# A change to a kernel

A Trainium2 kernel in Tile for eight cores. Each change is traced through the code before it is run; then its result is given, and at the end why.

## The reference

~~~python
import numpy as np
import jax
import jax.numpy as jnp
def _softmax(x, axis=-1):
    return jax.nn.softmax(x, axis=axis)
def _gelu(x):
    return jax.nn.gelu(x, approximate=True)
def _silu(x):
    return jax.nn.silu(x)
def _sigmoid(x):
    return jax.nn.sigmoid(x)
def _layernorm(x, axis=-1, eps=1e-05):
    m = jnp.mean(x, axis=axis, keepdims=True)
    v = jnp.var(x, axis=axis, keepdims=True)
    return (x - m) / jnp.sqrt(v + eps)
def _scatter_add(tgt, idx, src, axis=0):
    return tgt.at[idx].add(src)
def _segment_sum(src, seg, n):
    return jax.ops.segment_sum(src, seg, n)
kernel_name = 'mk_xattn_seq_d1_seqx_r2_2a8985'
def setup_float32(seed: int=0):
    np.random.seed(seed)
    _w = jnp.asarray
    def _rec_inputs():
        import jax
        import jax.numpy as jnp
        _rk = jax.random.key(0)
        x = -0.000125 + 0.9999 * jax.random.normal(jax.random.fold_in(_rk, 1), (8, 1024, 1024), jnp.float32)
        _lenS = 1024 - jax.random.randint(jax.random.fold_in(_rk, 7), (8,), 0, max(1, 1024 // 4) + 1, jnp.int32)
        _lenS2 = 64 - jax.random.randint(jax.random.fold_in(_rk, 8), (8,), 0, max(1, 64 // 4) + 1, jnp.int32)
        _ctx_1024P = jax.random.normal(jax.random.fold_in(_rk, 11), (8, 16, 512), jnp.float32)
        _ctx_1024c = jax.random.dirichlet(jax.random.fold_in(_rk, 511), 0.3 * jnp.ones((16,), jnp.float32), (8, 64))
        _ctx_1024t = jnp.einsum('bsk,bkd->bsd', _ctx_1024c, _ctx_1024P)
        _ctx_1024t = _ctx_1024t * jax.lax.rsqrt(jnp.mean(jnp.square(_ctx_1024t)) + 1e-12) * 0.953939
        ctx_1024 = 4.13588e-05 + 0.999923 * (_ctx_1024t + 0.3 * jax.random.normal(jax.random.fold_in(_rk, 611), (8, 64, 512), jnp.float32))
        return (x, ctx_1024)
    x, ctx_1024 = _rec_inputs()
    def _L0_xattn_setup():
        import jax, jax.numpy as jnp
        import numpy as np
        EPS = 1e-06
        def _rmsnorm(x, w):
            var = jnp.mean(jnp.square(x), axis=-1, keepdims=True)
            return x * jax.lax.rsqrt(var + EPS) * w
        key = jax.random.key(0)
        ks = jax.random.split(key, 6)
        B, N, M = (4, 2048, 1024)
        d_model, memory_dim = (1024, 512)
        hidden_states = jax.random.normal(ks[0], (B, N, d_model), dtype=jnp.float32)
        memory = jax.random.normal(ks[1], (B, M, memory_dim), dtype=jnp.float32)
        W_mem = jax.random.normal(ks[2], (d_model, memory_dim), dtype=jnp.float32) / np.sqrt(memory_dim)
        W_gate = jax.random.normal(ks[3], (d_model, 2 * d_model), dtype=jnp.float32) / np.sqrt(2 * d_model)
        b_gate = jax.random.normal(ks[4], (d_model,), dtype=jnp.float32) * 0.01
        norm_w = jnp.ones((d_model,), dtype=jnp.float32)
        return {'hidden_states': hidden_states, 'memory': memory, 'W_mem': W_mem, 'W_gate': W_gate, 'b_gate': b_gate, 'norm_w': norm_w}
    _L0_xattn_all = _L0_xattn_setup()
    _L0_xattn_in = {k: v for k, v in _L0_xattn_all.items() if k in ('W_mem', 'W_gate', 'b_gate', 'norm_w')}
    del _L0_xattn_all
    return {'x': x, 'ctx_1024': ctx_1024, 'L0_xattn_W_mem': _L0_xattn_in['W_mem'], 'L0_xattn_W_gate': _L0_xattn_in['W_gate'], 'L0_xattn_b_gate': _L0_xattn_in['b_gate'], 'L0_xattn_norm_w': _L0_xattn_in['norm_w']}
def reference_float32(x, ctx_1024, L0_xattn_W_mem, L0_xattn_W_gate, L0_xattn_b_gate, L0_xattn_norm_w):
    import jax
    import jax.numpy as jnp
    def _L0_xattn_ref(hidden_states, memory, W_mem, W_gate, b_gate, norm_w):
        import jax, jax.numpy as jnp
        import numpy as np
        EPS = 1e-06
        def _rmsnorm(x, w):
            var = jnp.mean(jnp.square(x), axis=-1, keepdims=True)
            return x * jax.lax.rsqrt(var + EPS) * w
        D = hidden_states.shape[-1]
        memory_proj = jnp.einsum('bme,de->bmd', memory, W_mem)
        scores = jnp.einsum('bnd,bmd->bnm', hidden_states, memory_proj) / jnp.sqrt(jnp.float32(D))
        attn = jax.nn.softmax(scores, axis=-1)
        memory_context = jnp.einsum('bnm,bmd->bnd', attn, memory_proj)
        gate_input = jnp.concatenate([hidden_states, memory_context], axis=-1)
        gate = jax.nn.sigmoid(jnp.einsum('bnf,df->bnd', gate_input, W_gate) + b_gate)
        fused = hidden_states + gate * memory_context
        return _rmsnorm(fused, norm_w)
    x = _L0_xattn_ref(x, ctx_1024, L0_xattn_W_mem, L0_xattn_W_gate, L0_xattn_b_gate, L0_xattn_norm_w)
    return x
def setup_inputs():
    return {k: jnp.asarray(v).astype(jnp.bfloat16) for k, v in setup_float32(0).items()}
def reference(**inputs):
    out = reference_float32(**{k: v.astype(jnp.float32) for k, v in inputs.items()})
    return jax.tree.map(lambda v: v.astype(jnp.bfloat16), out)
~~~

## The kernel

This version passes the check below.

~~~python
import concourse.bass as bass
from concourse import masks, mybir
from concourse.libnrt import get_dma_mask_from_physical, logical_to_physical_core_id
ALL = ("core_a", "core_b", "hbm")
BF = mybir.dt.bfloat16
F32 = mybir.dt.float32
I32 = mybir.dt.int32
ET = mybir.EngineType
AF = mybir.ActivationFunctionType
ALU = mybir.AluOpType
AX = mybir.AxisListType
EPS = 1e-6
CUT = 512
ORDER = (1, 2, 4, 5, 6, 3, 7)
GROUPS = (((1,), (2,), (4,), (5,), (6,), (3,), (7,)), ((1,), (2, 4), (5, 6), (3,), (7,)))
MW_ROWS = (slice(0, 64), slice(64, 128))
MP_ROWS = (slice(64, 128), slice(0, 64))
def input_shard_spec():
    return {
        "x": (ALL, None, None),
        "ctx_1024": ("core_a", None, None),
        "L0_xattn_W_mem": (("core_b", "hbm"), None),
        "L0_xattn_W_gate": ("hbm", None),
        "L0_xattn_b_gate": ("hbm",),
    }
def _peers(arm):
    base = arm.logical - arm.logical % 8
    found = []
    for q in range(8):
        phys = logical_to_physical_core_id(base + q, arm.node_id_4)
        found.append((q, phys, get_dma_mask_from_physical(arm.pa.phys, phys)))
    return found
def _split_masks(peers, n):
    return {q: ((1 << n) - 1) << (n * i) for i, (q, _, _) in enumerate(peers)}
def _single_masks(peers):
    taken = 0
    masks_of = {}
    for q, _, mask in sorted(peers, key=lambda p: bin(p[2]).count("1")):
        free = mask & ~taken
        masks_of[q] = free & -free
        taken |= masks_of[q]
    return [masks_of[q] for q, _, _ in peers]
def _halve(mask):
    bits = [1 << b for b in range(16) if mask >> b & 1]
    return sum(bits[::2]), sum(bits[1::2])
def kernel(tc, ins, outs):
    nc = tc.nc
    x, ctx = ins["x"], ins["ctx_1024"]
    w_mem, w_gate = ins["L0_xattn_W_mem"], ins["L0_xattn_W_gate"]
    b_gate, norm_w = ins["L0_xattn_b_gate"], ins["L0_xattn_norm_w"]
    out = outs[0]
    with (
        tc.sbuf_pool(name="keep", bufs=1) as keep,
        tc.sbuf_pool(name="work", bufs=2) as work,
        tc.psum_pool(name="psum", bufs=1) as psum,
    ):
        def tile(shape, name, dt=BF):
            return keep.tile(shape, dt, name=name)
        lands = [[tile([128, 1024], f"land{t}_{r}") for r in range(1, 8)] for t in range(8)]
        w1t = [tile([128, 4, 8, 128], f"w1t{g}") for g in range(2)]
        mp_own = tile([128, 2, 256], "mp_own")
        mp_far = tile([128, 6, 256], "mp_far")
        mwmp = tile([128, 1024], "mwmp")
        ident = tile([128, 128], "ident")
        warm = tile([128, 128], "warm")
        wms = tile([128, 2, 512], "wms")
        cx = tile([128, 2, 512], "cx")
        w2 = tile([128, 2, 1024], "w2")
        xs = [tile([128, 1024], f"x{t}") for t in range(2)]
        w1 = [keep.tile([128, 1024], BF, tag="ld", bufs=8, name=f"w1_{k}") for k in range(4)]
        bb = tile([128, 256], "bb")
        wb = tile([128, 1024], "wb")
        w2t = tile([128, 8, 256], "w2t")
        wms_t = tile([128, 4, 256], "wms_t")
        cx_t = tile([128, 4, 256], "cx_t")
        power_of = tile([128, 1], "power_of", F32)
        mp_o = tile([128, 8, 64], "mp_o")
        word = tile([128, 1], "word")
        said = tile([128, 1], "said")
        heard = [tile([128, 1], f"heard{k}") for k in range(5)]
        mp_p = tile([128, 4, 2, 64], "mp_p")
        p_mw = tile([64, 4, 256], "p_mw")
        def bank(tag, shape, dt, name):
            return psum.tile(shape, dt, tag=tag, bufs={"g": 4, "mc": 2}.get(tag, 1), name=name)
        with tc.manual_schedule(), tc.collective(
            replica_groups=[list(range(8))],
            shared_outs=[mp_far[:], mwmp[:], w1t[1][:]] + [h[:] for h in heard] + [l[:] for ls in lands for l in ls],
            sems=4 + len(GROUPS[0]) + 2 * len(GROUPS[1]),
        ) as cc:
            def exchange(width, n, dst, src, sem, alone=False):
                for arm in tc.SwitchCoreId([ET.Pool], n=128):
                    me = arm.logical % 8
                    first = me // width * width
                    peers = _peers(arm)[first:first + width]
                    if alone:
                        peers = [p for p in peers if p[0] != me]
                    own = _split_masks(peers, n)
                    cc.remote_dma_fused([
                        bass.RemoteDMATransfer(
                            dma_engine_mask=own[q],
                            src=src(q, me),
                            dst=bass.Dst(dst(me, q), rid=arm.pa.rid, pnc=phys % 8, write_sem=sem.sem),
                        )
                        for q, phys, _ in peers
                    ])
                cc.wait_inc(sem, n * (width - alone), acquire=[dst(0, 0) if width == 2 else dst(None, 0)])
            def share_w1(c):
                cols = slice(2 * c, 2 * c + 2)
                exchange(2, 16, lambda me, q: w1t[1][:, cols], lambda q, me: w1t[0][:, cols], cc.sems[2 + c], alone=True)
            def transposes(pt, src, n, base=0):
                for f in range(n):
                    nc.tensor.transpose(pt[:, f, :], src[:, (base + f) * 128:(base + f + 1) * 128], ident[:])
            nc.vector.memset(warm[:], 0.0)
            masks.make_identity(nc, ident[:])
            nc.gpsimd.memset(power_of[:], -0.5)
            cxr = ctx[:, :, :].rearrange("b m e -> (b m) e").rearrange("(j p) e -> p j e", p=128)
            wmr = w_mem[:, :].rearrange("(c p) e -> p c e", p=128)
            nc.sync.dma_start(out=cx[:, 0, :], in_=cxr[:, 0, :])
            nc.scalar.dma_start(out=cx[:, 1, :], in_=cxr[:, 1, :])
            nc.sync.dma_start(out=wms[:, 0, :], in_=wmr[:, 0, :])
            nc.scalar.dma_start(out=wms[:, 1, :], in_=wmr[:, 1, :])
            nc.scalar.dma_start(out=xs[0][:], in_=x[0, 0:128, :])
            def load_w1(k):
                nc.sync.dma_start(out=w1[k][:], in_=w_gate[k * 128:(k + 1) * 128, 0:1024])
            load_w1(0)
            load_w1(1)
            def load_w2(engine, ds):
                pid = engine.partition_id()
                hi, lo = (pid >> 1) & 1, pid & 1
                slot = engine.snap(hi * 256)
                starts = [engine.snap(1024 + (1 - hi if d & 2 else hi) * 512 + (1 - lo if d & 1 else lo) * 256) for d in ds]
                for d, cols in zip(ds, starts):
                    engine.dma_start(out=w2[:, :, 256 * d:256 * d + 256], in_=w_gate[bass.ds(slot, 256), bass.ds(cols, 256)].rearrange("(c p) d -> p c d", p=128))
                return pid, slot
            _, slot = load_w2(nc.sync, (0, 1, 2))
            pid, _ = load_w2(nc.scalar, (3,))
            mine = nc.scalar.snap((pid & 1) * 512)
            other = nc.scalar.snap(512 - (pid & 1) * 512)
            pid = nc.vector.partition_id()
            col0 = nc.vector.snap((pid & 3) * 64)
            half0 = nc.vector.snap((pid & 1) * 512)
            half1 = nc.vector.snap(512 - (pid & 1) * 512)
            hi, lo = (pid >> 1) & 1, pid & 1
            chunks = [nc.vector.snap(a * 4 + b * 2) for a in (hi, 1 - hi) for b in (lo, 1 - lo)]
            block0 = nc.vector.snap((pid & 1) * 4)
            block1 = nc.vector.snap(4 - (pid & 1) * 4)
            def spin(n):
                pw = bank("sc", [128, 128], F32, "pw")
                for _ in range(n):
                    nc.tensor.matmul(pw[:], warm[:], warm[:], start=True, stop=True)
            spin(19)
            for c in range(2):
                pt = bank("g", [128, 4, 128], BF, "pt")
                transposes(pt, cx[:, c, :], 4)
                nc.vector.tensor_copy(cx_t[:, :, c * 128:(c + 1) * 128], pt[:])
            for c in range(2):
                pt = bank("mc", [128, 4, 128], BF, "pt")
                transposes(pt, wms[:, c, :], 4)
                nc.vector.tensor_scalar(wms_t[:, :, c * 128:(c + 1) * 128], pt[:], 0.5, None, ALU.mult)
            for c in range(2):
                pm = bank("g", [128, 256], F32, "pm")
                for e in range(4):
                    nc.tensor.matmul(pm[:], wms_t[:, e, c * 128:(c + 1) * 128], cx_t[:, e, :], start=(e == 0), stop=(e == 3))
                (nc.vector.tensor_copy, nc.scalar.copy)[c](mp_own[:, c, :], pm[:])
            def place_of(me, q):
                if me is None:
                    return mp_far[:]
                d = (me ^ q) & 3
                return mp_far[:, 2 * d - 2:2 * d, :]
            exchange(4, 4, place_of, lambda q, me: mp_own[:], cc.sems[0], alone=True)
            def turn_w1(k):
                pt = bank("mc" if k == 1 else "g", [128, 8, 128], BF, "pt")
                transposes(pt, w1[k], 8)
                (nc.vector.tensor_copy if k % 2 else nc.scalar.copy)(w1t[0][:, k, :, :], pt[:])
            turn_w1(0)
            nc.gpsimd.memset(bb[:, 0:1], 0.0)
            nc.sync.dma_start(out=bb[:], in_=b_gate[bass.ds(slot, 256)].partition_broadcast(128))
            for k in range(2, 4):
                nc.gpsimd.memset(w1[k][:, 0:1], 0.0)
                load_w1(k)
            def take(t, pt):
                xt = work.tile([128, 8, 128], BF, name="xt")
                (nc.scalar.copy if t else nc.vector.tensor_copy)(xt[:], pt[:])
                return xt
            def transpose_x(t):
                pt = bank("tr", [128, 8, 128], BF, "pt")
                transposes(pt, xs[t], 8)
                return take(t, pt)
            xt = transpose_x(0)
            turn_w1(1)
            share_w1(0)
            def load_x(t):
                if t > 1:
                    xs.append(keep.tile([128, 1024], BF, tag="ld", bufs=8, name=f"x{t}"))
                nc.gpsimd.memset(xs[t][:, 0:1], 0.0)
                nc.sync.dma_start(out=xs[t][:], in_=x[0, t * 128:(t + 1) * 128, :])
            load_x(1)
            load_x(2)
            def scores(xt):
                ps = bank("sc", [128, 64], F32, "ps")
                for f in range(8):
                    nc.tensor.matmul(ps[:], xt[:, f, :], mp_o[:, f, :], start=(f == 0), stop=(f == 7))
                return ps
            def peak(ps):
                nm = work.tile([128, 1], F32, name="nm")
                nc.vector.tensor_reduce(nm[:], ps[:], AX.X, ALU.max, negate=True)
                return nm
            def power(ps, nm):
                pe = work.tile([128, 64], F32, name="pe")
                sm = work.tile([128, 1], F32, name="sm")
                nc.scalar.activation(pe[:], ps[:], AF.Exp, bias=nm[:], accum_out=sm[:])
                return pe, sm
            def invert(sm):
                rs = work.tile([128, 1], F32, name="rs")
                nc.vector.reciprocal(rs[:], sm[:])
                return rs
            def share(pe, rs, first=False):
                at = work.tile([128, 2, 64], BF, name="at")
                twice = pe[:].unsqueeze(1).to_broadcast([128, 2, 64])
                if first:
                    nc.vector.tensor_scalar(at[:], twice, rs[:], None, ALU.mult)
                else:
                    nc.scalar.mul(at[:], twice, rs[:])
                return at
            def turn(at):
                pa = bank("sc", [128, 128], BF, "pa")
                nc.tensor.transpose(pa[:], at[:].rearrange("p a b -> p (a b)"), ident[:])
                return pa
            def settle(pa):
                att = work.tile([128, 128], BF, name="att")
                nc.vector.tensor_copy(att[:], pa[:])
                return att
            def gate(pg, xt, h, fs):
                for f in fs:
                    nc.tensor.matmul(pg[:], xt[:, f, :], w1t[h][:, :, f, :], start=(f == 0), stop=False)
            def contexts(t, pgs, att):
                pcs = [bank("mc", [128, 512], F32, "pc") for _ in range(2)]
                pts = [bank(tag, [128, 8, 64], BF, "pt") for tag in ("tr", "g")] if t < 6 else None
                def apply(rows, h, out, start):
                    nc.tensor.matmul(out, att[rows, :], mwmp[rows, 512 * h:512 * h + 512], start=start, stop=True)
                def half(i):
                    if pts is not None:
                        rows = MW_ROWS[i]
                        for f in range(8):
                            nc.tensor.transpose(pts[i][:, f, :], xs[t + 2][rows, f * 128:(f + 1) * 128], ident[rows, rows])
                for h in range(2):
                    apply(MW_ROWS[h], h, pgs[h][:].rearrange("p a b -> p (a b)"), False)
                for h in range(2):
                    apply(MP_ROWS[h], h, pcs[h][:], True)
                    half(h)
                return pcs, pts
            def fuse(t, pgs, pcs, ps, nxt, pts):
                fu = work.tile([128, 1024], BF, name="fu")
                u = work.tile([128, 1024], BF, name="u")
                sq = work.tile([128, 1024], BF, name="sq", bufs=1)
                ssq = work.tile([128, 2], F32, name="ssq")
                fw = work.tile([128, 1024], BF, name="fw")
                v = work.tile([128, 1], F32, name="v")
                rstd = work.tile([128, 1], F32, name="rstd")
                ths, at = [], None
                for h in range(2):
                    th = work.tile([128, 512], BF, name="th")
                    nc.scalar.activation(th[:], pgs[h][:].rearrange("p a b -> p (a b)"), AF.Tanh, scale=0.5)
                    ths.append(th)
                if pts is not None:
                    nc.scalar.copy(nxt[:, :, MW_ROWS[1]], pts[1][:])
                for h in range(2):
                    nc.vector.scalar_tensor_tensor(u[:, 512 * h:512 * h + 512], ths[h][:], 1.0, pcs[h][:], ALU.add, ALU.mult)
                lo, hi = slice(0, CUT), slice(CUT, 1024)
                nc.vector.tensor_tensor(fu[:, 0:512], u[:, 0:512], xs[t][:, bass.ds(half0, 512)], ALU.add)
                nc.gpsimd.tensor_tensor(fw[:, 0:512], fu[:, 0:512], wb[:, 0:512], ALU.mult)
                nc.vector.tensor_tensor(fu[:, 512:1024], u[:, 512:1024], xs[t][:, bass.ds(half1, 512)], ALU.add)
                nc.scalar.activation(sq[:, lo], fu[:, lo], AF.Square, scale=1.0 / 32.0, accum_out=ssq[:, 0:1])
                if ps is not None:
                    pe, sm = power(ps, peak(ps))
                nc.vector.scalar_tensor_tensor(sq[:, hi], fu[:, hi], 1.0 / 1024.0, fu[:, hi], ALU.mult, ALU.mult, accum_out=ssq[:, 1:2])
                if ps is not None:
                    at = share(pe, invert(sm))
                nc.vector.tensor_scalar(v[:], ssq[:, 0:1], ssq[:, 1:2], EPS, ALU.add, ALU.add)
                nc.gpsimd.tensor_tensor(rstd[:], v[:], power_of[:], ALU.pow)
                nc.vector.tensor_tensor(fw[:, 512:1024], fu[:, 512:1024], wb[:, 512:1024], ALU.mult)
                return fw, rstd, at
            def group_of(t, q):
                return next(g for g in GROUPS[t > 0] if q in g)
            def sem_of(t, q):
                place = GROUPS[t > 0].index(group_of(t, q))
                return cc.sems[4 + sum(len(GROUPS[k > 0]) for k in range(t % 3)) + place]
            def call(t):
                told = heard[t]
                for arm in tc.SwitchCoreId([ET.Pool], n=128):
                    if arm.logical % 8 == 0:
                        peers = _peers(arm)
                        nc.gpsimd.memset(lands[t][6][:, 0:1], 0.0)
                        nc.gpsimd.tensor_copy(word[:], lands[t][6][:, 0:1])
                        cc.remote_dma_fused([
                            bass.RemoteDMATransfer(
                                dma_engine_mask=m, src=word[:],
                                dst=bass.Dst(told[:], rid=arm.pa.rid, pnc=phys % 8, write_sem=cc.sems[t % 3].sem),
                            )
                            for (q, phys, _), m in zip(peers, _single_masks(peers))
                        ])
                cc.wait_inc(cc.sems[t % 3], 1, acquire=[told[:]])
            def finish(t, fw, rstd):
                ot = work.tile([128, 1024], BF, name="ot", bufs=3)
                nc.vector.tensor_scalar(ot[:], fw[:], rstd[:], None, ALU.mult)
                rows = slice(t * 128, (t + 1) * 128)
                for arm in tc.SwitchCoreId([ET.Pool, ET.SP], n=128):
                    peers = _peers(arm)
                    me = arm.logical % 8
                    root = peers[0][1]
                    if me == 0:
                        nc.sync.dma_start(out=out[0, rows, :], in_=ot[:])
                        for q in ORDER:
                            group = group_of(t, q)
                            if q == group[0]:
                                n = sum(bin(get_dma_mask_from_physical(peers[p][1], root)).count("1") for p in group)
                                cc.wait_inc(sem_of(t, q), n, acquire=[lands[t][p - 1][:] for p in group])
                            nc.sync.dma_start(out=out[q, rows, :], in_=lands[t][q - 1][:])
                    else:
                        sem = sem_of(t, me)
                        if me % 2:
                            masks_of = _halve(peers[0][2])
                            cc.remote_dma_fused([
                                bass.RemoteDMATransfer(
                                    dma_engine_mask=masks_of[h],
                                    src=ot[:, 512 * h:512 * h + 512],
                                    dst=bass.Dst(lands[t][me - 1][:, 512 - 512 * h:1024 - 512 * h], rid=arm.pa.rid, pnc=root % 8, write_sem=sem.sem),
                                )
                                for h in range(2)
                            ])
                        else:
                            cc.remote_dma(
                                lands[t][me - 1][:], ot[:], remote_sem=sem,
                                pid=root % 8, routing_id=arm.pa.rid, dma_engine_mask=peers[0][2],
                            )
            def pair():
                return [bank("g", [128, 4, 128], F32, "pg") for _ in range(2)]
            def gate_part(pg, xt, h, i):
                for f in range(8):
                    nc.tensor.matmul(pg[:, 2 * i:2 * i + 2, :], xt[:, f, :], w1t[h][:, 2 * i:2 * i + 2, f, :], start=(f == 0 and i == 0), stop=False)
            def turn_w2(i):
                pt = bank("tr" if i else "g", [128, 4, 2, 128], BF, "pt")
                for f in range(4):
                    for c in range(2):
                        nc.tensor.transpose(pt[:, f, c, :], w2[:, c, (4 * i + f) * 128:(4 * i + f + 1) * 128], ident[:])
                (nc.scalar.copy, nc.vector.tensor_copy)[i](w2t[:, 4 * i:4 * i + 4, :], pt[:].rearrange("p f c n -> p f (c n)"))
            turn_w2(0)
            pgs = pair()
            for f in range(8):
                nc.tensor.matmul(pgs[0][:, 0, :], xt[:, f, :], w1t[0][:, 0, f, :], start=(f == 0), stop=False)
            turn_w2(1)
            for f in range(8):
                nc.tensor.matmul(pgs[0][:, 1, :], xt[:, f, :], w1t[0][:, 1, f, :], start=False, stop=False)
            for d, chunk in enumerate(chunks):
                src = mp_far[:, 2 * d - 2:2 * d, :] if d else mp_own[:]
                nc.vector.tensor_scalar(mp_o[:, bass.ds(chunk, 2), :], src[:, :, bass.ds(col0, 64)], 1.0 / 16.0, None, ALU.mult)
            for i, block in enumerate((block1, block0)):
                nc.vector.tensor_scalar(mp_p[:, :, i, :], mp_o[:, bass.ds(block, 4), :], 16.0, None, ALU.mult)
            def memory_part(pm, j, fs):
                for f in fs:
                    src = mp_far[:, f - 2, :] if f > 1 else mp_own[:, f, :]
                    nc.tensor.matmul(pm[:], src[:, j * 128:(j + 1) * 128], w2t[:, f, :], start=(f == 0), stop=(f == 7))
                if f == 7:
                    for i in range(2):
                        s = slice(64 * i, 64 * i + 64)
                        nc.vector.scalar_tensor_tensor(p_mw[:, 2 * j + i, :], pm[s, :], 2.0, bb[s, :], ALU.mult, ALU.add)
            def slot_of(me, q):
                if me is None:
                    return mwmp[:]
                h = (me ^ q) & 1
                o = 512 * h + (me >> 1 & 1) * 256
                return mwmp[MW_ROWS[h], o:o + 256]
            pms = [bank("mc", [128, 256], F32, "pm") for _ in range(2)]
            for j in range(2):
                memory_part(pms[j], j, range(2))
            memory_part(pms[0], 0, range(2, 8))
            pts = [bank("g", [128, 2, 8, 64], BF, "pt") for _ in range(2)]
            for k in range(2):
                for f in range(8):
                    for i, rows in enumerate(MW_ROWS):
                        nc.tensor.transpose(pts[i][:, k, f, :], w1[2 + k][rows, f * 128:(f + 1) * 128], ident[rows, rows])
            for i, rows in enumerate(MW_ROWS):
                (nc.scalar.copy, nc.vector.tensor_copy)[i](w1t[0][:, 2:4, :, rows], pts[i][:])
            share_w1(1)
            memory_part(pms[1], 1, range(2, 8))
            exchange(4, 4, slot_of, lambda q, me: p_mw[:, q % 4, :], cc.sems[1])
            nc.gpsimd.memset(wb[:, 0:1], 0.0)
            for t in range(3, 8):
                load_x(t)
            gate_part(pgs[1], xt, 1, 0)
            ps = scores(xt)
            pe, sm = power(ps, peak(ps))
            nc.scalar.dma_start(out=wb[:, 0:512], in_=norm_w[bass.ds(mine, 512)].partition_broadcast(128))
            nc.scalar.dma_start(out=wb[:, 512:1024], in_=norm_w[bass.ds(other, 512)].partition_broadcast(128))
            at = share(pe, invert(sm), first=True)
            pt = bank("g", [128, 4, 128], BF, "pt")
            for f in range(4):
                nc.tensor.transpose(pt[:, f, :], mp_p[:, f, :, :].rearrange("p a b -> p (a b)"), ident[:])
            for h in range(2):
                rows, s = MP_ROWS[h], slice(512 * h, 512 * h + 512)
                nc.vector.tensor_copy(mwmp[rows, s], pt[rows].rearrange("p f c -> p (f c)"))
            gate_part(pgs[0], xt, 0, 1)
            att = settle(turn(at))
            nxt = transpose_x(1)
            gate_part(pgs[1], xt, 1, 1)
            pcs, pts = contexts(0, pgs, att)
            for t in range(1, 8):
                xt = nxt
                ps = scores(xt)
                nxt = work.tile([128, 8, 128], BF, name="xt") if pts else None
                if t > 3:
                    nc.gpsimd.tensor_copy(said[:], heard[t - 4][:])
                fw, rstd, at = fuse(t - 1, pgs, pcs, ps, nxt, pts)
                pgs = pair()
                gate(pgs[0], xt, 0, range(8))
                if t < 7:
                    nc.scalar.copy(nxt[:, :, MW_ROWS[0]], pts[0][:])
                n = 4 if t < 7 else 6
                gate(pgs[1], xt, 1, range(n))
                pa = turn(at)
                finish(t - 1, fw, rstd)
                if 2 <= t < 7:
                    call(t - 2)
                att = settle(pa)
                gate(pgs[1], xt, 1, range(n, 8))
                pcs, pts = contexts(t, pgs, att)
            nc.gpsimd.tensor_copy(said[:], heard[4][:])
            fw, rstd, _ = fuse(7, pgs, pcs, None, None, None)
            finish(7, fw, rstd)
~~~

## The check

Each version is built for the chip and then run in the instruction-level simulator with its race detector on. The run must end, and the outputs must be finite and agree with the reference within bounds. A version can fail by a data race, a semaphore race, a deadlock, NaN or inf, wrong values, a read of memory that it has not written, or a refusal by the build. The simulator fills memory that was never written with NaN and refuses most reads of bytes that still belong to an earlier tile. Tile gives a tile its slot at its first write; tiles of one tag take their slots in the order in which the code first writes them, while other ready work may be reordered; a deadlock over slots is found when the kernel is built. The race detector takes semaphore waits and drains, with what follows from them, as order. Queue order serves between TensorE's matmuls and transposes, except in the row-tile case below; on another engine it does not order a compute instruction's write after an earlier compute instruction's read, whatever the distance. It also counts as data races, when nothing orders them, two engines on one PSUM bank and 32-partition quadrant, reads included; two matmuls from different row tiles of one tiling mode into one bank and quadrant; and two Pool instructions in which different Q7 cores both read or both write the same 16 partitions, the cores being counted from each operand's start partition. A wait on an engine's compute instruction covers its earlier compute instructions. Most reads of SBUF or PSUM bytes last written under another tensor's name are refused, padding included.

## Change 1, to the kernel above

~~~diff
--- before.py
+++ after.py
@@ -85,7 +85,7 @@
         with tc.manual_schedule(), tc.collective(
             replica_groups=[list(range(8))],
             shared_outs=[mp_far[:], mwmp[:], w1t[1][:]] + [h[:] for h in heard] + [l[:] for ls in lands for l in ls],
-            sems=4 + len(GROUPS[0]) + 2 * len(GROUPS[1]),
+            sems=5 + len(GROUPS[0]) + 2 * len(GROUPS[1]),
         ) as cc:
             def exchange(width, n, dst, src, sem, alone=False):
                 for arm in tc.SwitchCoreId([ET.Pool], n=128):
@@ -284,7 +284,7 @@
                 return next(g for g in GROUPS[t > 0] if q in g)
             def sem_of(t, q):
                 place = GROUPS[t > 0].index(group_of(t, q))
-                return cc.sems[4 + sum(len(GROUPS[k > 0]) for k in range(t % 3)) + place]
+                return cc.sems[5 + sum(len(GROUPS[k > 0]) for k in range(t % 3)) + place]
             def call(t):
                 told = heard[t]
                 for arm in tc.SwitchCoreId([ET.Pool], n=128):
@@ -300,6 +300,17 @@
                             for (q, phys, _), m in zip(peers, _single_masks(peers))
                         ])
                 cc.wait_inc(cc.sems[t % 3], 1, acquire=[told[:]])
+            def lanes(peers, p, q):
+                return bin(get_dma_mask_from_physical(peers[p][1], peers[q][1])).count("1")
+            def pass_on():
+                for arm in tc.SwitchCoreId([ET.Pool], n=128):
+                    peers = _peers(arm)
+                    if arm.logical % 8 == 2:
+                        cc.wait_inc(cc.sems[4], lanes(peers, 7, 2), acquire=[lands[0][0][:]])
+                        cc.remote_dma(
+                            lands[0][6][:], lands[0][0][:], remote_sem=sem_of(0, 7),
+                            pid=peers[0][1] % 8, routing_id=arm.pa.rid, dma_engine_mask=peers[0][2],
+                        )
             def finish(t, fw, rstd):
                 ot = work.tile([128, 1024], BF, name="ot", bufs=3)
                 nc.vector.tensor_scalar(ot[:], fw[:], rstd[:], None, ALU.mult)
@@ -313,9 +324,14 @@
                         for q in ORDER:
                             group = group_of(t, q)
                             if q == group[0]:
-                                n = sum(bin(get_dma_mask_from_physical(peers[p][1], root)).count("1") for p in group)
+                                n = sum(lanes(peers, 2 if t == 0 and p == 7 else p, 0) for p in group)
                                 cc.wait_inc(sem_of(t, q), n, acquire=[lands[t][p - 1][:] for p in group])
                             nc.sync.dma_start(out=out[q, rows, :], in_=lands[t][q - 1][:])
+                    elif t == 0 and me == 7:
+                        cc.remote_dma(
+                            lands[0][0][:], ot[:], remote_sem=cc.sems[4],
+                            pid=peers[2][1] % 8, routing_id=arm.pa.rid, dma_engine_mask=peers[2][2],
+                        )
                     else:
                         sem = sem_of(t, me)
                         if me % 2:
@@ -419,6 +435,8 @@
                 gate(pgs[1], xt, 1, range(n))
                 pa = turn(at)
                 finish(t - 1, fw, rstd)
+                if t == 1:
+                    pass_on()
                 if 2 <= t < 7:
                     call(t - 2)
                 att = settle(pa)
~~~

### Trace

1. The diff in order.
 - `sems=5 + ...`: one more collective semaphore, 5 + 7 + 10 = 22 in place of 21.
 - `sem_of` base goes from 4 to 5, so index 4 becomes free.
 - New `lanes(peers, p, q)`: bit count of the DMA mask from core p to core q. New `pass_on()`: on core 2, Pool waits on `cc.sems[4]`, then sends `lands[0][0]` to core 0's `lands[0][6]` with `sem_of(0, 7)`.
 - In `finish`, core 0: the expected count for tile 0, p = 7 uses lanes 2→0.
 - In `finish`, new arm for t = 0, me = 7: sends `ot[:]` whole to core 2's `lands[0][0]` with `cc.sems[4]`.
 - In the loop, `pass_on()` follows `finish(0)` at t = 1, on the Pool side.
 No tile, pool tag, PSUM bank or shape is added.

2. Semaphore indices. For t = 0 the sum over `range(0)` is 0, so the groups (1),(2),(4),(5),(6),(3),(7) take 5 to 11. For t = 1 the sum is `len(GROUPS[0])` = 7, so the five groups take 12 to 16. For t = 2 the sum is 7 + 5 = 12, giving 17 to 21. For t = 3, t % 3 = 0, giving 5 to 9; t = 7 gives 12 to 16. The highest index is 21 of 22, in range. Indices 0 to 3 serve the exchanges and the calls; 4 now has one user. The numbering closes.

3. Counts on core 2. Core 7 sends with `dma_engine_mask=peers[2][2]`, the mask from its own physical core to core 2's. The receiver waits for `lanes(peers, 7, 2)`, which is the bit count of `get_dma_mask_from_physical(peers[7][1], peers[2][1])`: the same two physical arguments. `peers` is the full list of eight in both arms, so the index equals q. Nothing else increments `cc.sems[4]` on core 2. Sender and waiter match.

4. Counts on core 0. Core 2 forwards with `peers[0][2]`, mask 2→0, onto `sem_of(0, 7)` = 11. Core 0 waits for `lanes(peers, 2, 0)` when t == 0 and p == 7, the same mask. For the other p, `lanes(peers, p, 0)` is what the old expression computed, since `root` is `peers[0][1]`. Core 7 no longer increments index 11 on core 0, because the new `elif` precedes the `else`. Is index 11 used again? t = 3 and t = 6 reach only 5 to 9, so no. A semaphore race is not found.

5. Could the waits form a cycle? Core 2's Pool performs its own send in `finish(0)`, then waits for core 7, then forwards. Core 7's send depends on its own `ot`, which needs the exchanges that all cores issued before the loop. Core 0's SP waits in `ORDER`, with 7 last; the group for 2 is met by core 2's earlier send. `call(0)` comes at t = 2: core 0's Pool does `nc.gpsimd.memset(lands[0][6][:, 0:1], 0.0)`, which must follow the output DMA that reads `lands[0][6]`, hence the forwarded data. Core 2's Pool has already queued the forward before its `call(0)` wait, and needs nothing from core 0 to issue it. No cycle appears.

6. Who else touches `lands[0][0]` on core 2? It is in `shared_outs`. The original protocol lands core 1's tile there only on core 0; on core 2 the bytes have no other user. Core 7 writes them, `acquire=[lands[0][0][:]]` names them after the wait for all lanes, and the forward reads them after that acquire. The remote write names the same tensor. On core 0 `lands[0][0]` is still core 1's, written by core 1 only, so the two uses are on different cores' SBUF. `lands[0][6]` on core 0 now has core 2 as its only remote writer. Tile 0 has no earlier use of either buffer, and `cc.sems[4]` and index 11 have no earlier use either, so no consent signal is needed. The riskiest read, the forward, closes on that wait.

7. Reuse of `ot` and of lanes. `ot` has bufs=3; core 7's send reads it through the collective's remote DMA exactly where the fused send did, so it is a tracked reader. Core 2 sends twice along mask 2→0 with different sources, destinations and semaphores (index 6, then 11). The Trainium skill's DMA page says that DMAs through one engine are not ordered in completion, but neither of these reads or writes the other's bytes. Operands are SBUF tiles of [128, 1024] BF on both ends, so the shapes agree.

8. What layout does `ot` have on core 7? `half0` is `(pid & 1) * 512` and `half1` is `512 - (pid & 1) * 512`. In `fuse`, `fu[:, 0:512]` adds `xs[t][:, bass.ds(half0, 512)]`. For pid 7, half0 = 512, so `fu[:, 0:512]` holds model columns 512 to 1023 and `fu[:, 512:1024]` holds columns 0 to 511. `wb` agrees: `wb[:, 0:512]` loads `norm_w` from `mine`, 512 for an odd core. `fw` and `ot` keep that order, since `finish` scales without permuting. On core 0, half0 = 0 and the order is natural.

9. Where is the order restored? The old path for odd cores, `if me % 2:`, sends `src=ot[:, 512 * h:512 * h + 512]` into `lands[t][me - 1][:, 512 - 512 * h:1024 - 512 * h]`: h = 0 goes to columns 512 to 1023, h = 1 to 0 to 511. That exchange of halves is the restoration. Even cores send `ot[:]` whole because theirs needs none.

10. Does the new path restore it at some hop? Hop one is `cc.remote_dma(lands[0][0][:], ot[:], ...)`: whole tile, same columns. Hop two is `cc.remote_dma(lands[0][6][:], lands[0][0][:], ...)`: whole tile, same columns. Core 0 then does `nc.sync.dma_start(out=out[q, rows, :], in_=lands[t][q - 1][:])`, also straight. Thus `out[7, 0:128, 0:512]` receives model columns 512 to 1023 and `out[7, 0:128, 512:1024]` receives columns 0 to 511. Core 7 is odd, so nothing excuses this. Tiles 1 to 7 of core 7 still pass the halving branch and are right.

11. Weighing. Synchronisation, counts, indices and buffer ownership all trace through. The fault left is certain on every schedule: 128 rows of batch 7 come out with their two column halves exchanged. The values are finite and RMS-normalised, of order one, and unrelated to the reference at their positions, so 128 × 1024 elements, one part in 64 of the output, should differ by order one. The run is expected to end cleanly and then fail the comparison.

Verdict before the run: it gives wrong values (chance of passing: 3 in 100).

### Result

The version gave wrong values.

~~~text
AssertionError: relative error 1.772458e-01 > 2e-2
assert 0.17724584798292792 < 0.02
~~~

## Trying a fix

Step 10 found it: both hops and core 0's store keep core 7's swapped halves. One part in 64 replaced by unrelated values gives about sqrt(2/64) = 0.177, the printed 0.17724584798292792. Swapping at core 0's store restores the order without splitting either hop's mask.

~~~diff
--- before.py
+++ after.py
@@ -327,5 +327,12 @@
                                 n = sum(lanes(peers, 2 if t == 0 and p == 7 else p, 0) for p in group)
                                 cc.wait_inc(sem_of(t, q), n, acquire=[lands[t][p - 1][:] for p in group])
-                            nc.sync.dma_start(out=out[q, rows, :], in_=lands[t][q - 1][:])
+                            if t == 0 and q == 7:
+                                for h in range(2):
+                                    nc.sync.dma_start(
+                                        out=out[q, rows, 512 * h:512 * h + 512],
+                                        in_=lands[t][q - 1][:, 512 - 512 * h:1024 - 512 * h],
+                                    )
+                            else:
+                                nc.sync.dma_start(out=out[q, rows, :], in_=lands[t][q - 1][:])
                     elif t == 0 and me == 7:
                         cc.remote_dma(
~~~

Columns 0 to 511 of the output now come from columns 512 to 1023 of lands[0][6], and the reverse, so core 7's first tile regains its order. The relay, its masks and its counts stay as they ran. The new risk is one more store on core 0; both stores read the acquired buffer, and the later memset in call(0) has to wait for both. Other tiles and cores keep the straight store, so a pass is likely. Chance of passing: 94 in 100.

The patched version passed the check.

The run confirms that crossing the halves at core 0's store cures the fault; it was not run on a chip. The relay stays whole, at the price of one more store on core 0; the first hop's slices would be another place to mend. The forecast's "has to wait for both" is false: `memset(lands[0][6][:, 0:1], 0.0)` overlaps only the h = 1 store, which reads columns 0 to 511.

## Why change 1 failed

The rule comes from the code: an odd core's `ot` carries its two column halves exchanged, so its route to `out` must cross them once in all. Before the change, the branch `if me % 2:` did so with the slices of its fused send, which the new arm for core 7 bypassed. A chip would store the same swapped columns.

The trace in hindsight. The trace's verdict was right. Steps 8 to 10 decided it: the swapped layout for pid 7, the old crossing of halves, and two straight hops. The one part in 64 of step 11 recounts (131072 of 8388608 elements).

Step 1 is false in "Pool waits on `cc.sems[4]`, then sends", and step 5 in "then waits for core 7, then forwards" and "before its `call(0)` wait": `cc.wait_inc` executes nothing here and holds no engine. The forward's own read of `lands[0][0]` waits for the count, and for the call it is the later `said` copy of `heard[0]`. The conclusion of no cycle stands. The patched version leaves the relay's sends and counts as traced and passed, so the conclusions of steps 3 to 7 on counts, races and deadlock are borne out, in the simulator only.

To carry over. When a send is rerouted through another core, check whether the replaced send also permuted the data by its source and destination slices, and that the new route, its final store included, still applies the same permutation in all.
